# A change to a kernel

A Trainium2 kernel in raw Bass. Each change is traced through the code before it is run; then its result is given, and at the end why.

## The inputs

From the reference program:

~~~python
kernel_name = 'mk_adaln_d1_jaxref_r8_ad3f20'
_drawn_inputs = setup_inputs
def setup_inputs(seed: int=0):
    np.random.seed(seed)
    _w = jnp.asarray
    def _L0_attn_setup():
        import jax, jax.numpy as jnp
        import numpy as np
        NUM_HEADS = 16
        LN_EPS = 1e-05
        key = jax.random.key(seed)
        ks = jax.random.split(key, 5)
        B, S, E = (4, 128, 128)
        x = jax.random.normal(ks[0], (B, S, E), dtype=jnp.float32)
        Wq = jax.random.normal(ks[1], (E, E), dtype=jnp.float32) * E ** (-0.5)
        Wk = jax.random.normal(ks[2], (E, E), dtype=jnp.float32) * E ** (-0.5)
        Wv = jax.random.normal(ks[3], (E, E), dtype=jnp.float32) * E ** (-0.5)
        Wo = jax.random.normal(ks[4], (E, E), dtype=jnp.float32) * E ** (-0.5)
        gamma = jnp.ones((E,), dtype=jnp.float32)
        beta = jnp.zeros((E,), dtype=jnp.float32)
        return {'x': x, 'Wq': Wq, 'Wk': Wk, 'Wv': Wv, 'Wo': Wo, 'gamma': gamma, 'beta': beta}
    _L0_attn_in = _L0_attn_setup()
    def _L0_ffn_setup():
        import jax, jax.numpy as jnp
        import numpy as np
        E, K = (8, 2)
        key = jax.random.key(seed)
        ks = jax.random.split(key, 5)
        B, S, H, I = (2, 128, 128, 512)
        scale_h = 1.0 / np.sqrt(H)
        scale_i = 1.0 / np.sqrt(I)
        return {'hidden_states': jax.random.normal(ks[0], (B, S, H), jnp.float32), 'conf_w': jax.random.normal(ks[1], (E, H), jnp.float32) * 0.1 * scale_h, 'conf_b': jnp.zeros((E,), jnp.float32), 'gate_w': jax.random.normal(ks[2], (E, I, H), jnp.float32) * scale_h, 'up_w': jax.random.normal(ks[3], (E, I, H), jnp.float32) * scale_h, 'down_w': jax.random.normal(ks[4], (E, H, I), jnp.float32) * scale_i, 'wealth': jnp.ones((E,), jnp.float32)}
    _L0_ffn_in = _L0_ffn_setup()
    _L0_c = _w((lambda *s: np.random.randn(*s).astype(np.float32) * 0.05)(8, 128))
    _L0_wmod = _w((lambda *s: np.random.randn(*s).astype(np.float32) * 0.05)(128, 6 * 128) * 128 ** (-0.5))
    _d = {'L0_attn_x': _L0_attn_in['x'], 'L0_attn_Wq': _L0_attn_in['Wq'], 'L0_attn_Wk': _L0_attn_in['Wk'], 'L0_attn_Wv': _L0_attn_in['Wv'], 'L0_attn_Wo': _L0_attn_in['Wo'], 'L0_attn_gamma': _L0_attn_in['gamma'], 'L0_attn_beta': _L0_attn_in['beta'], 'L0_ffn_conf_w': _L0_ffn_in['conf_w'], 'L0_ffn_conf_b': _L0_ffn_in['conf_b'], 'L0_ffn_gate_w': _L0_ffn_in['gate_w'], 'L0_ffn_up_w': _L0_ffn_in['up_w'], 'L0_ffn_down_w': _L0_ffn_in['down_w'], 'L0_ffn_wealth': _L0_ffn_in['wealth'], 'L0_c': _L0_c, 'L0_wmod': _L0_wmod}
    _x0 = _d['L0_attn_x']
    _d['L0_attn_x'] = jax.random.normal(jax.random.fold_in(jax.random.key(seed), 1), (8, 512, 128), dtype=_x0.dtype)
    del _x0
    return _d
def setup_inputs(seed=0):
    import zlib
    import numpy as np
    out = dict(_drawn_inputs(seed))
    spreads = {'L0_attn_gamma': (1.0, 0.2),
     'L0_attn_beta': (0.0, 0.33),
     'L0_ffn_conf_b': (0.0, 0.1),
     'L0_ffn_wealth': (1.0, 0.2)}
    factors = {}
    for name, (base, spread) in spreads.items():
        noise = np.random.default_rng([zlib.crc32(name.encode()), seed]).standard_normal(out[name].shape)
        drawn = base * np.exp(spread * noise) if base else spread * noise
        out[name] = jnp.asarray(drawn.astype(out[name].dtype))
    for name, factor in factors.items():
        out[name] = (out[name] * factor).astype(out[name].dtype)
    return out
~~~

## The kernel

This version passes the check below. Parts that the changes do not touch are left out, as marked.

~~~python
# ... lines 1 to 3 stand in the diff
ALU = mybir.AluOpType
ACT = mybir.ActivationFunctionType
AX = mybir.AxisListType
F32 = mybir.dt.float32
BF16 = mybir.dt.bfloat16
I32 = mybir.dt.int32
P = 128
B = 8
S = 512
E = 128
H = 16
D = E // H
TB = S // P
G = 4
J = H // G
NT = B * TB
# ... lines 20 to 24 left out
STEPS = B * G
# ... lines 26 to 29 left out
UNITS = 10
NBANKS, TBANKS = 4, 2
CHUNKS = (0, 1, 3, 2)
NX = 8
FF = 512
FC = FF // P
REGION = B * S + P
ROW = 132
TOK = B * S
FTILES = (2 * TOK) // P + NX - 1
PAIR = 2 * TB
YROWS = 2 * TOK + 2 * NX * P + TB
XROWS = NX * REGION + NX * P
U = 6
# ... lines 44 to 49 stand in the diff
        return [(0, k, 3, 512)]
    if k < 8:
# ... lines 52 to 65 left out
def adaln_attention_moe(nc, x, cT, wmod, wqT, wkT, wvT, woT, gamma, beta,
# ... lines 67 to 69 left out
    xd = nc.dram_tensor("dispatched", [XROWS, ROW], F32, kind="Internal").ap()
    yd = nc.dram_tensor("expert_out", [YROWS, E], F32, kind="Internal").ap()
    with ExitStack() as ctx:
        def sb(name, shape, dt=F32):
            return ctx.enter_context(nc.sbuf_tensor(name, shape, dt))
        sems = {}
        def sem(name):
            sems[name] = ctx.enter_context(nc.semaphore(name))
            return sems[name]
        psN = ctx.enter_context(nc.psum_tensor("psN", [P, NBANKS, 512], F32))
        psT = ctx.enter_context(nc.psum_tensor("psT", [P, TBANKS, 512], F32))
        psO = ctx.enter_context(nc.psum_tensor("psO", [P, 512], F32))
        psM = ctx.enter_context(nc.psum_tensor("psM", [P, 512], F32))
        xall = sb("xall", [P, B, TB, E])
# ... lines 84 to 88 left out
        vaug = sb("vaug", [P, TB, H, 32])
# ... lines 90 to 97 left out
        on = sb("on", [P, TB, E])
        onn = sb("onn", [P, TB, E])
        lnT = sb("lnT", [P, S])
        proj = sb("proj", [P, TB, E])
# ... lines 102 to 110 left out
        stO = sb("stO", [P, TB, 6])
        mvO = sb("mvO", [P, TB, 2])
# ... lines 113 to 125 left out
        modbc = sb("modbc", [P, B, 4, E])
# ... lines 127 to 138 left out
        ones = sb("ones", [P, P])
        before_t = sb("before_t", [P, P])
        padtok = sb("padtok", [P, 2 * NX], I32)
        best1, best2, rank1, rank2, dbid, edbid, wsum, wfirst = (
# ... lines 143 to 145 left out
        rows = sb("rows", [P, TB, ROW])
        xn2 = sb("xn2", [P, TB, E])
        h2T = sb("h2T", [P, S])
        st2 = sb("st2", [P, TB, 6])
        mv2 = sb("mv2", [P, TB, 2])
        vare2 = sb("vare2", [P, TB])
        rstd2 = sb("rstd2", [P, TB])
        en = sb("en", [P, TB, NX])
        bids, masked_b, t2, t3, first, second, both = (
            sb(n, [P, TB, NX]) for n in ("bids", "masked_b", "t2", "t3", "first", "second", "both"))
        taken = sb("taken", [P, TB + 1, NX])
# ... lines 157 to 161 left out
        base = sb("base", [P, NX])
# ... lines 163 to 165 left out
        thr = sb("thr", [P, NT])
        jv_i = sb("jv_i", [P, FTILES], I32)
        jv = sb("jv", [P, FTILES])
        part_i = sb("part_i", [P, 1], I32)
        part = sb("part", [P, 1])
        ntile = sb("ntile", [P, NX])
# ... lines 172 to 177 stand in the diff
        dsc = [sb(f"dsc{i}", [P, 4]) for i in range(U)]
        dest = [sb(f"dest{i}", [P, 1], I32) for i in range(U)]
        ew_in, fc_in = sem("ew_in"), sem("fc_in")
# ... lines 181 to 190 stand in the diff
        xgT_full, xgT_ready, ew_ready, g_full, u_full, sg_ready, hh_ready = (
            sem("xgT_full"), sem("xgT_ready"), sem("ew_ready"), sem("g_full"), sem("u_full"), sem("sg_ready"),
            sem("hh_ready"))
        y_full, dsc_chain, y_ready = sem("y_full"), sem("dsc_chain"), sem("y_ready")
        y_out = [sem(f"y_out{i}") for i in range(U)]
        yp_in = [sem(f"yp_in{i}") for i in range(B)]
        second_ready, c2_chain, fin_ready = sem("second_ready"), sem("c2_chain"), sem("fin_ready")
        fin_out = sem("fin_out")
        c_in, wm_in, w_in = sem("c_in"), sem("wm_in"), sem("w_in")
        x_in = [sem(f"x_in{b}") for b in range(B)]
        zeroed, ident_ready, consts_ready, vaug_set = sem("zeroed"), sem("ident_ready"), sem("consts_ready"), sem("vaug_set")
# ... lines 202 to 216 left out
        t_full, exp_done, masked = sem("t_full"), sem("exp_done"), sem("masked")
        pv_done, oT_ready, og_full, og_rec, og_done = (
            sem("pv_done"), sem("oT_ready"), sem("og_full"), sem("og_rec"), sem("og_done"))
        so_chain, rso_chain, rso_ready, onn_ready = sem("so_chain"), sem("rso_chain"), sem("rso_ready"), sem("onn_ready")
        lnT_full, lnT_ready, wo_full, proj_ready, x1_ready = (
            sem("lnT_full"), sem("lnT_ready"), sem("wo_full"), sem("proj_ready"), sem("x1_ready"))
        out_done = sem("out_done")
        banks = [psN[:, i] for i in range(NBANKS)] + [psT[:, i] for i in range(TBANKS)]
        psG, psU, psX = banks[0:2], banks[2:4], banks[5][:, 0:P]
        psY = psO[:, 0:E]
        psF = banks[0:4]
        abs8, clamp8, sign8 = (probs[0:B, 1, i * 4 * E:(i + 1) * 4 * E].rearrange("p (i e) -> p i e", i=4)
# ... lines 229 to 235 stand in the diff
        space_q = [qst_all[:].rearrange("p g j s -> p (g j s)").bitcast(F32), 0]
        def carve(space, *shape):
# ... lines 238 to 245 left out
            return v.rearrange("p (" + " ".join(names) + ") -> p " + " ".join(names),
                               **dict(zip(names, shape)))
# ... lines 248 to 262 stand in the diff
              for b in range(B)]
        def slots_of(b):
            return slots_last if isinstance(b, int) and b == B - 1 else slots
        passed = {e: sem(f"passed_{e}") for e in ("sp", "pe", "dve", "pool")}
        def hold(name, eng, s, value):
            eng.wait_ge(s, value)
            if not isinstance(value, int):
                eng.sem_inc(passed[name], 1)
        def step_at(b, g, n):
            return b + (g + n) // G, (g + n) % G
        def has_earlier(b):
            return not (isinstance(b, int) and b == 0)
# ... lines 275 to 292 left out
        def _(sp):
# ... lines 294 to 344 left out
            for g in range(G):
                sp.wait_ge(consts_ready, g + 1)
# ... lines 347 to 349 left out
            def tile_in(i, u):
                j = U * i + u
                if not (isinstance(i, int) and i == 0):
                    hold("sp", sp, xgT_full, j - U + 1)
# ... lines 354 to 372 stand in the diff
                tile_in(TURNS - 1, u)
            pairs_in(sp, 0)
            for b in range(B):
                sp.wait_ge(fin_ready, b + 1)
                sp.dma_start(out[b].rearrange("(n p) e -> p n e", p=P), xall[:, b]).then_inc(fin_out, 16)
            sp.wait_ge(fin_out, 16 * B)
        @block.tensor
        def _(pe):
            bank = [None]
            def take(free=None):
                if bank[0] is not None:
                    pe.wait_ge(*bank[0])
                bank[0] = free
# ... lines 386 to 407 left out
            def values(b, g, c):
# ... lines 409 to 415 left out
                base, stride, _ = probs_block(blk)
# ... lines 417 to 422 left out
            def turn_values(b, g):
                take((og_done, 4 * b + g + 1))
                pe.wait_ge(oT_ready, 4 * b + g + 1)
                for n in range(TB):
                    mm = pe.transpose(psM[:, n * P:(n + 1) * P], oT[:, n * P:(n + 1) * P], identf[:])
                mm.then_inc(og_full, 1)
# ... lines 429 to 450 left out
            def turn_attn(b):
                take((lnT_ready, b + 1))
                pe.wait_ge(onn_ready, b + 1)
                for n in range(TB):
                    mm = pe.transpose(psM[:, n * P:(n + 1) * P], onn[:, n, :], identf[:])
                mm.then_inc(lnT_full, 1)
            def project_o(b):
                take((proj_ready, b + 1))
                for n in range(TB):
                    mm = pe.matmul(psM[:, n * P:(n + 1) * P], lnT[:, n * P:(n + 1) * P], wo[:], start=True, stop=True)
                mm.then_inc(wo_full, 1)
# ... lines 462 to 464 left out
            def turn_h(b):
                if h_bank(b) is psM:
                    take((h2T_ready, b + 1))
                pe.wait_ge(h2_ready, b + 1)
                for n in range(TB):
                    mm = pe.transpose(h_bank(b)[:, n * P:(n + 1) * P], rows_of(b)[:, n, 0:E], identf[:])
                mm.then_inc(h2T_full, 1)
            def experts(b):
# ... lines 473 to 481 left out
                mm.then_inc(z_full, 1)
            def rank(b):
                if h_bank(b) is psM:
                    take((r_chain, LINKS * b + 21))
                else:
                    pe.wait_ge(z_ready, b + 1)
                pe.wait_ge(taken_chain, 5 * b + 6)
# ... lines 489 to 494 stand in the diff
                        nat(*step_at(b, g, 2), k)
                    if k < UNITS:
# ... lines 497 to 526 left out
                            project_v(b + 1)
# ... lines 528 to 533 stand in the diff
            for i in range(2):
                mm = pe.matmul(psM[:, i * B:(i + 1) * B], wm[:, i * E:(i + 1) * E], csil[:], start=True, stop=True)
            mm.then_inc(modT_full, 1)
            take((mod8_chain, 1))
            pe.matmul(psM[0:B, :], csil[:], wm[:, 2 * E:6 * E], start=True, stop=True).then_inc(mod8_full, 1)
# ... lines 539 to 561 left out
            L = B - 1
# ... lines 563 to 579 stand in the diff
                if not (isinstance(i, int) and j == 0):
                    pe.wait_ge(xgT_ready, j)
                pe.transpose(psX, xg[u][:, 0:E], identf[:]).then_inc(xgT_full, 1)
            def gate_up(i, u):
# ... lines 584 to 593 left out
            def down(i, u):
# ... lines 595 to 601 left out
                                   start=(c == 0), stop=(c == FC - 1))
# ... lines 603 to 619 stand in the diff
        @block.scalar
        def _(act):
            act.wait_ge(c_in, 16)
            nc.scalar.activation(cse[:], cs[:], ACT.Exp, scale=-1.0).then_inc(c_exp, 1)
            def h_norm(b, tiles=range(TB)):
                if 0 in tiles:
                    act.wait_ge(rsr_ready, b + 1)
                    if has_earlier(b):
                        act.wait_ge(h2_ready, b)
# ... lines 629 to 643 left out
            def o_norm(b, tiles=range(TB)):
# ... lines 645 to 692 left out
            def keep_attn(b):
                act.wait_ge(lnT_full, b + 1)
                nc.scalar.activation(lnT[:], psM[:], ACT.Identity, scale=gam[:, 0:1], bias=bet[:, 0:1]
                                     ).then_inc(lnT_ready, 1)
# ... lines 697 to 699 left out
            def keep_h(b):
                act.wait_ge(h2T_full, b + 1)
                if has_earlier(b):
                    act.wait_ge(z_full, b)
                nc.scalar.activation(h2T[:], h_bank(b)[:], ACT.Copy).then_inc(h2T_ready, 1)
            def keep_z(b):
                act.wait_ge(z_full, b + 1)
                if has_earlier(b):
                    act.wait_ge(r_chain, LINKS * (b - 1) + 1 if isinstance(b, int) else LINKS * b)
                nc.scalar.activation(en[:].rearrange("p n e -> p (n e)"), h_bank(b)[:, 0:TB * NX], ACT.Exp, scale=-1.0
                                     ).then_inc(z_ready, 1)
            def exp_bids(b):
                act.wait_ge(r_chain, LINKS * b + 16)
                nc.scalar.activation(edbid[:], dbid[:], ACT.Exp).then_inc(ed_ready, 1)
# ... lines 714 to 757 left out
            for b in range(EARLY):
                keep_spread(b, psT[:, b % TBANKS])
            keep_max(0, 0)
            shift_in(1)
            high(1, q_full, qparts, q_hi)
# ... lines 763 to 776 stand in the diff
                if not (isinstance(i, int) and j < 2):
# ... lines 778 to 780 left out
            def silu(i, u):
                j, par = U * i + u, u % 2
                act.wait_ge(g_full, j + 1)
                if not (isinstance(i, int) and j < 2):
                    act.wait_ge(hh_ready, j - 1)
                nc.scalar.activation(sg[par], psG[par], ACT.Silu).then_inc(sg_ready, 1)
            def at(i, u):
                return i + u // U, u % U
            def turn(i, last=False):
                for u in range(LAST if last else U):
                    if not (last and u == LAST - 1):
                        keep_weights(*at(i, u + 1))
                    silu(i, u)
# ... lines 794 to 802 stand in the diff
            for b in range(B):
# ... lines 804 to 809 left out
        def _(dve):
# ... lines 811 to 819 left out
            def stats(src, s6, chain, tiles):
                for n in tiles:
                    V.bn_stats(s6[:, n, :], src[:, n, :]).then_inc(chain, 1)
            def mean_var(s6, m2, chain, b, used):
                if used is not None and has_earlier(b):
                    hold("dve", dve, used, b)
                hold("dve", dve, chain, 8 * b + 4)
                for n in range(TB):
                    V.bn_aggr(m2[:, n, :], s6[:, n, :]).then_inc(chain, 1)
            def norm(src, m2, rs, dst, done, tiles):
                for n in tiles:
                    last = V.tensor_scalar(dst[:, n, :], src[:, n, :], m2(n), rs(n), ALU.subtract, ALU.mult)
                if TB - 1 in tiles:
                    last.then_inc(done, 1)
# ... lines 834 to 870 left out
            def normalise(b, g):
# ... lines 872 to 880 left out
            def gate_out(b):
                dve.wait_ge(wo_full, b + 1)
                if not (isinstance(b, int) and b == 0):
                    dve.wait_ge(x1_ready, b)
                nc.vector.tensor_tensor(proj[:], psM[:].rearrange("p (n e) -> p n e", n=TB),
                                        modbc[:, b, 0:1, :].broadcast_to([P, TB, E]), ALU.mult).then_inc(proj_ready, 1)
            def h_stats(b, tiles):
                hold("dve", dve, x1_ready, b + 1)
                stats(xall[:, b], st2, sr_chain, tiles)
            def over(ap, shape):
                return ap.unsqueeze(2).broadcast_to(shape)
            grid = [P, TB, NX]
            def route(b, i):
                def done(n):
                    hold("dve", dve, r_chain, LINKS * b + n)
                def last(ins):
# ... lines 897 to 903 stand in the diff
                    last(V.reciprocal(t3[:], t2[:]))
                if i == 2:
                    done(2)
                    last(V.tensor_tensor(bids[:], t3[:], wealth_bc[:].unsqueeze(1).broadcast_to(grid), ALU.mult))
# ... lines 908 to 963 left out
            def step(b, g):
                for k in range(NAT):
# ... lines 966 to 1012 left out
                    if has_batch(b - 1):
                        if g == 1:
# ... lines 1015 to 1017 left out
                            if k == 3:
                                stats(on, stO, so_chain, (2, 3))
                            if k == 4:
# ... lines 1021 to 1031 stand in the diff
            nc.vector.tensor_copy(modT[:, 0, :], psM[:, 0:B]).then_inc(modT_ready, 1)
            dve.wait_ge(mod8_full, 1)
            nc.vector.tensor_copy(mod8[:].rearrange("p i e -> p (i e)"), psM[0:B, :]).then_inc(mod8_chain, 1)
# ... lines 1035 to 1051 left out
            for i in (0, 3):
                nc.vector.scalar_tensor_tensor(out=mod8[:, i, :], in0=sign8[:, i, :], scalar=-1.0, in1=clamp8[:, i, :],
                                               op0=ALU.add, op1=ALU.mult).then_inc(mod8_chain, 1)
            nc.vector.tensor_scalar_add(mod8[:, 2, :], mod8[:, 2, :], 1.0).then_inc(mod8_chain, 1)
            dve.wait_ge(mod8_chain, 10)
            nc.vector.nop().then_inc(mod8_ready, 1)
# ... lines 1058 to 1060 left out
            for dst, src in ((pri, pri_i), (base, base_i), (thr, thr_i), (jv, jv_i), (part, part_i), (tok, tok_i)):
                link(V.tensor_copy(dst[:], src[:]))
# ... lines 1063 to 1068 stand in the diff
            for k in range(NAT):
                maxima(0, 0, k)
# ... lines 1071 to 1078 left out
            residue(1, q_hi, qparts, qres, q_r1, q_parts)
            middle(1, qres, qparts, q_r1, q_mid)
# ... lines 1081 to 1136 stand in the diff
                if not (isinstance(i, int) and j < 2):
                    dve.wait_ge(u_full, j - 1)
                V.tensor_copy(xgT[par], psX).then_inc(xgT_ready, 1)
            def multiply(i, u):
# ... lines 1141 to 1145 left out
                V.tensor_tensor(hh[par], sg[par], psU[par], ALU.mult).then_inc(hh_ready, 1)
            def weights(i, u):
# ... lines 1148 to 1156 left out
                V.scalar_tensor_tensor(out=d[:, 1:2], in0=m[:, C_E0:C_E0 + 1], scalar=e, in1=m[:, C_W1:C_W1 + 1],
                                       op0=ALU.not_equal, op1=ALU.mult).then_inc(dsc_chain, 1)
                V.tensor_scalar(d[:, 2:3], m[:, C_E0:C_E0 + 1], e, float(TB), ALU.not_equal, ALU.mult).then_inc(dsc_chain, 1)
                dve.wait_ge(dsc_chain, 5 * j + 3)
                V.tensor_tensor(d[:, 3:4], d[:, 0:1], d[:, 1:2], ALU.add).then_inc(dsc_chain, 1)
                V.tensor_tensor(dest[u][:], d[:, 2:3], m[:, C_TOK:C_TOK + 1], ALU.add).then_inc(dsc_chain, 1)
            def weigh(i, u):
                j = U * i + u
                dve.wait_ge(y_full, j + 1)
                dve.wait_ge(dsc_chain, 5 * j + 5)
# ... lines 1167 to 1183 stand in the diff
            for b in range(B):
                dve.wait_ge(second_ready, b + 1)
                total = psF[b % len(psF)].rearrange("p (n e) -> p n e", n=TB)
                V.tensor_tensor(total, total, yp[b][:, 0], ALU.add).then_inc(c2_chain, 1)
# ... lines 1188 to 1191 left out
        def _(pool):
            gp = nc.gpsimd
# ... lines 1194 to 1226 left out
            def o_inv(b):
                inv_shift(mvO, vareO, rstdO, shiftO, so_chain, onn_ready, rso_chain, rso_ready, b)
            def h_inv(b):
                inv_shift(mv2, vare2, rstd2, shift2, sr_chain, xr_ready, rsr_chain, rsr_ready, b)
# ... lines 1231 to 1233 left out
            def mask(b, g, c):
                base, stride, units = probs_block(CHUNKS[c])
# ... lines 1236 to 1239 left out
            def add_attn(b):
                hold("pool", pool, proj_ready, b + 1)
                gp.tensor_tensor(xall[:, b], xall[:, b], proj[:], ALU.add).then_inc(x1_ready, 1)
            def h_scale(b):
                hold("pool", pool, xr_ready, b + 1)
# ... lines 1245 to 1257 stand in the diff
                    hold("pool", pool, taken_chain, 5 * b + 2 + n)
                    gp.tensor_tensor(taken[:, n + 1], taken[:, n], both[:, n], ALU.add).then_inc(taken_chain, 1)
            def scatter(b, tiles):
                hold("pool", pool, r_chain, LINKS * (b + 1))
                for n in tiles:
                    for k in range(2):
                        gp.indirect_dma_start(xd[:, :], bass.IndirectOffsetOnAxis(ap=slots_of(b)[:, k, n:n + 1], axis=0),
                                              rows_of(b)[:, n, :], None).then_inc(dispatched, 16)
# ... lines 1266 to 1294 left out
            gp.affine_select(out=rowsel, in_=rowsel, compare_op=ALU.not_equal, fill=1.0, base=0,
                             pattern=[[-1, B], [0, P]], channel_multiplier=1).then_inc(mod8_ready, 1)
            gp.memset(vaug[:], 0.0).then_inc(vaug_set, 1)
# ... lines 1298 to 1303 stand in the diff
                             pattern=[[1, P]], channel_multiplier=-1).then_inc(f_const, 1)
            gp.iota(pri_i[:], pattern=[[-1, NX]], base=NX, channel_multiplier=0)
            gp.iota(base_i[:], pattern=[[REGION, NX]], base=0, channel_multiplier=0)
# ... lines 1307 to 1311 left out
            gp.iota(padtok[:], pattern=[[P, 2 * NX]], base=2 * TOK, channel_multiplier=1).then_inc(f_const, 1)
            low(0, qres, qparts, q_mid, q_parts)
            low(0, kres, kparts, k_mid, k_parts)
# ... lines 1315 to 1335 stand in the diff
                send(TURNS - 1, u)
            for b in range(B):
                pool.wait_ge(c2_chain, 2 * b + 2)
                gp.tensor_tensor(xall[:, b], xall[:, b], yp[b][:, 0], ALU.add).then_inc(fin_ready, 1)
# ... lines 1340 to 1372 left out
~~~

## The check

Each version is built for the chip and then run in the instruction-level simulator with its race detector on. The run must end, and the outputs must be finite and agree with the reference within bounds. A version can fail by a data race, a semaphore race, a deadlock, NaN or inf, wrong values, a read of memory that it has not written, or a refusal by the build. The simulator fills memory that was never written with NaN and refuses most reads of bytes that still belong to an earlier tile.

## Change 1, to the kernel above

~~~diff
--- before.py
+++ after.py
@@ -1,3 +1,4 @@
+import math
 from contextlib import ExitStack
 import concourse.bass as bass
 from concourse import mybir
@@ -44,6 +45,11 @@
 TURNS = -(-FTILES // U)
 LAST = FTILES - U * (TURNS - 1)
 LINKS = 27
+HEAD = 5
+FULL_B = 5
+N1 = U * HEAD
+N2 = FTILES - N1
+assert N1 * P <= 2 * S * FULL_B - NX * (P - 1)
 C_TOK, C_E0, C_W0, C_W1 = 128, 129, 130, 131
 def nat_blocks(k):
     if k < 4:
@@ -172,6 +178,14 @@
         cums = [sb(f"cums{i}", [P, 4 + NX]) for i in range(2)]
         counts = sb("counts", [P, NX])
         padslots = sb("padslots", [P, NX], I32)
+        full_base = sb("full_base", [P, NX])
+        nfull = sb("nfull", [P, NX])
+        nhead = sb("nhead", [P, NX + 1])
+        passed_by = sb("passed_by", [P, N2 * NX])
+        tile_used = sb("tile_used", [P, N2])
+        tile_row = sb("tile_row", [P, N2])
+        minus_z = sb("minus_z", [P, TB * NX])
+        euler = sb("euler", [P, TB * NX])
         tile_e = sb("tile_e", [P, FTILES])
         tile_row_i = sb("tile_row_i", [P, FTILES], I32)
         tile_w_i = sb("tile_w_i", [P, FTILES], I32)
@@ -181,10 +195,11 @@
         f_zero, f_const, f_chain = sem("f_zero"), sem("f_const"), sem("f_chain")
         sr_chain, rsr_chain, rsr_ready, xr_ready = sem("sr_chain"), sem("rsr_chain"), sem("rsr_ready"), sem("xr_ready")
         h2_chain, h2_ready, h2T_full, h2T_ready = sem("h2_chain"), sem("h2_ready"), sem("h2T_full"), sem("h2T_ready")
-        z_full, z_ready = sem("z_full"), sem("z_ready")
+        z_full, z_ready, z_minus, euler_set = sem("z_full"), sem("z_ready"), sem("z_minus"), sem("euler_set")
         taken_chain = sem("taken_chain")
         r_chain, ed_ready, slot_full, count_full = (
             sem("r_chain"), sem("ed_ready"), sem("slot_full"), sem("count_full"))
+        head_counted = sem("head_counted")
         dispatch_ready, tiles_ready, dispatched, pads_out = (
             sem("dispatch_ready"), sem("tiles_ready"), sem("dispatched"), sem("pads_out"))
         xg_in = [sem(f"xg_in{i}") for i in range(U)]
@@ -229,7 +244,6 @@
                                for i in range(3))
         wm = probs[:, 0, 0:6 * E]
         rowsel = down_w[0:B, NX - 2:NX].rearrange("p e c f -> p (e c f)").rearrange("p (b t) -> p b t", b=B)
-        space_v = [vaug[:].rearrange("p n h c -> p (n h c)"), 0]
         space_p = [probs[:, 1, :], 0]
         space_w = [probs[:, 0, :], 0]
         space_k = [kst_all[:].rearrange("p g j s -> p (g j s)").bitcast(F32), 0]
@@ -248,15 +262,13 @@
         sg, hh = ([carve(space_p, FF) for _ in range(2)] for _ in range(2))
         ew = [carve(space_w, 2, FF) for _ in range(2)]
         xgT = [carve(space_p, P) for _ in range(2)]
-        passed_by, passed_n = (carve(space_p, FTILES, NX) for _ in range(2))
-        over_thr = carve(space_v, NX, NT)
-        tile_used, tile_row = (carve(space_v, FTILES) for _ in range(2))
+        over_thr = passed_by[:, 0:NX * NT].rearrange("p (e i) -> p e i", e=NX)
         xg = [carve(space_k, ROW) for _ in range(U)]
         ysb = [carve(space_k, E) for _ in range(U)]
         padrows = carve(space_q, 2 * NX, ROW)
         rows_last = carve(space_k, TB, ROW)
         def h_bank(b):
-            return psN[:, 0] if isinstance(b, int) and b == B - 2 else psM
+            return psT[:, 0] if isinstance(b, int) and b == B - 2 else psM
         def rows_of(b):
             return rows_last if isinstance(b, int) and b == B - 1 else rows
         yp = [probs[:, b // 4, b % 4 * 2 * TB * E:(b % 4 + 1) * 2 * TB * E].rearrange("p (k n e) -> p k n e", k=2, n=TB)
@@ -354,19 +366,26 @@
                     hold("sp", sp, dsc_chain, 5 * (j - U + 1))
                 row = sp.value_load(tile_row_i[0:1, bass.ds(j, 1)], min_val=0, max_val=XROWS - P)
                 sp.dma_start(xg[u], xd[bass.ds(row, P), :]).then_inc(xg_in[u], 16)
-            sp.wait_ge(dispatch_ready, 1)
-            sp.dma_start(xd[NX * REGION:XROWS, :].rearrange("(n p) c -> p n c", p=P), padrows[:, NX:, :]
-                         ).then_inc(pads_out, 16)
-            sp.wait_ge(dispatch_ready, 2)
-            for e in range(NX):
+            def pads_out_of(e):
+                if e == 0:
+                    sp.wait_ge(dispatch_ready, 1)
+                    sp.dma_start(xd[NX * REGION:XROWS, :].rearrange("(n p) c -> p n c", p=P), padrows[:, NX:, :]
+                                 ).then_inc(pads_out, 16)
+                    sp.wait_ge(dispatch_ready, 2)
                 row = sp.value_load(padslots[0:1, e:e + 1], min_val=0, max_val=XROWS - P)
                 sp.dma_start(xd[bass.ds(row, P), :], padrows[:, e, :]).then_inc(pads_out, 16)
+            sp.wait_ge(dispatched, 16 * 2 * TB * FULL_B)
+            sp.wait_ge(t_full, UNITS * (STEPS - 2))
+            sp.wait_ge(tiles_ready, 1)
+            for j in range(N1):
+                tile_in(*divmod(j, U))
+                if N1 - 7 <= j < N1 - 3:
+                    pads_out_of(2 * (j - N1 + 7))
+                    pads_out_of(2 * (j - N1 + 7) + 1)
             sp.wait_ge(pads_out, 16 * (1 + NX))
-            sp.wait_ge(tiles_ready, 1)
+            sp.wait_ge(tiles_ready, 2)
             sp.wait_ge(dispatched, 16 * 2 * NT)
-            for u in range(U):
-                tile_in(0, u)
-            with sp.Fori(1, TURNS - 1) as i:
+            with sp.Fori(HEAD, TURNS - 1) as i:
                 for u in range(U):
                     tile_in(i, u)
             for u in range(LAST):
@@ -489,6 +508,14 @@
                 pe.matmul(h_bank(b)[:, 0:TB * NX], before_t[:], both[:].rearrange("p n e -> p (n e)"), start=True, stop=False)
                 pe.matmul(h_bank(b)[:, 0:TB * NX], ones[:], taken[:, 0:TB].rearrange("p n e -> p (n e)"),
                           start=False, stop=True).then_inc(slot_full, 1)
+            def count_head():
+                take((head_counted, 1))
+                pe.wait_ge(taken_chain, 5 * FULL_B + 1)
+                pe.matmul(psM[:, 0:NX], ones[:], taken[:, TB], start=True, stop=True).then_inc(count_full, 1)
+            def count_all():
+                take()
+                pe.wait_ge(taken_chain, 5 * B + 1)
+                pe.matmul(psM[:, 0:NX], ones[:], taken[:, TB], start=True, stop=True).then_inc(count_full, 1)
             def step(b, g):
                 for k in range(NAT):
                     if there(b, g, 2):
@@ -528,6 +555,8 @@
                     if has_batch(b - 1):
                         if g == 2 and k == 7:
                             project_o(b - 1)
+                    if (b, g, k) == (B - 1, 0, 6):
+                        count_head()
             pe.wait_ge(wm_in, 16)
             pe.wait_ge(c_silu, 1)
             take((modT_ready, 1))
@@ -563,17 +592,25 @@
             turn_values(L, 2)
             for c in range(1, TB):
                 values(L, 3, c)
-            turn_values(L, 3)
-            turn_attn(L)
-            turn_h(L - 1)
-            project_o(L)
-            experts(L - 1)
-            turn_h(L)
-            rank(L - 1)
-            experts(L)
-            rank(L)
-            take()
-            pe.matmul(psM[:, 0:NX], ones[:], taken[:, TB], start=True, stop=True).then_inc(count_full, 1)
+            def between(j):
+                if j == 0:
+                    turn_values(L, 3)
+                if j == 3:
+                    turn_attn(L)
+                    turn_h(L - 1)
+                if j == 4:
+                    project_o(L)
+                if j == 5:
+                    experts(L - 1)
+                if j == 9:
+                    turn_h(L)
+                if j == 10:
+                    rank(L - 1)
+                    experts(L)
+                if j == 15:
+                    rank(L)
+                if j == 17:
+                    count_all()
             def turn_in(i, u):
                 j, par = U * i + u, u % 2
                 pe.wait_ge(xg_in[u], 16 * (i + 1))
@@ -603,17 +640,23 @@
                 mm.then_inc(y_full, 1)
             def at(i, u):
                 return i + u // U, u % U
-            def turn(i, first=False, last=False):
+            def turn(i, last=False):
                 for u in range(LAST if last else U):
                     if not (last and u == LAST - 1):
                         turn_in(*at(i, u + 1))
                     gate_up(i, u)
-                    if not (first and u < 1):
-                        down(*at(i, u - 1))
+                    down(*at(i, u - 1))
             pe.wait_ge(tiles_ready, 1)
+            pe.wait_ge(exp_done, UNITS * STEPS)
             turn_in(0, 0)
-            turn(0, first=True)
-            with pe.Fori(1, TURNS - 1) as i:
+            for j in range(N1):
+                turn_in(*divmod(j + 1, U))
+                gate_up(*divmod(j, U))
+                between(j)
+                if j > 0:
+                    down(*divmod(j - 1, U))
+            pe.wait_ge(tiles_ready, 2)
+            with pe.Fori(HEAD, TURNS - 1) as i:
                 turn(i)
             turn(TURNS - 1, last=True)
             down(TURNS - 1, LAST - 1)
@@ -763,14 +806,17 @@
             all_steps(step)
             h_norm(B - 2, (2, 3))
             keep_values(B - 1, 3)
-            o_norm(B - 1)
-            keep_attn(B - 1)
-            keep_h(B - 2)
-            keep_z(B - 2)
-            exp_bids(B - 2)
-            keep_h(B - 1)
-            keep_z(B - 1)
-            exp_bids(B - 1)
+            L = B - 1
+            def between(j):
+                if j == 2:
+                    o_norm(L)
+                if j == 3:
+                    keep_attn(L)
+                    keep_h(L - 1)
+                if j == 7:
+                    h_norm(L)
+                if j == 9:
+                    keep_h(L)
             def keep_weights(i, u):
                 j, par = U * i + u, u % 2
                 e = act.value_load(tile_w_i[0:1, bass.ds(j, 1)], min_val=0, max_val=NX - 1)
@@ -794,9 +840,15 @@
             nc.scalar.preload_act_table(ACT.Silu)
             act.wait_ge(ew_in, 16 * 12)
             act.wait_ge(tiles_ready, 1)
+            act.wait_ge(pv_done, TB * (STEPS - 1))
             keep_weights(0, 0)
-            turn(0)
-            with act.Fori(1, TURNS - 1) as i:
+            for j in range(N1):
+                if j == N1 - 1:
+                    act.wait_ge(tiles_ready, 2)
+                keep_weights(*divmod(j + 1, U))
+                silu(*divmod(j, U))
+                between(j)
+            with act.Fori(HEAD, TURNS - 1) as i:
                 turn(i)
             turn(TURNS - 1, last=True)
             pairs_in(act, 1)
@@ -897,7 +949,7 @@
                     ins.then_inc(r_chain, 1)
                 slot = h_bank(b)[:, 0:TB * NX].rearrange("p (n e) -> p n e", n=TB)
                 if i == 0:
-                    hold("dve", dve, z_ready, b + 1)
+                    dve.wait_ge(z_ready, b + 1)
                     last(V.tensor_scalar_add(t2[:], en[:], 1.0))
                 if i == 1:
                     done(1)
@@ -1021,11 +1073,62 @@
                                 mean_var(stO, mvO, so_chain, b - 1, onn_ready)
                         if g == 2 and k == 8:
                             gate_out(b - 1)
+                    if (b, g, k) == (B - 1, 0, 7):
+                        dve.wait_ge(count_full, 1)
+                        V.tensor_tensor(counts[:], psM[:, 0:NX], full_base[:], ALU.subtract).then_inc(head_counted, 1)
+                    if (b, g, k) == (B - 1, 2, 4):
+                        dve.wait_ge(head_counted, 1)
+                        tiles_of(nfull)
+                        running(nfull)
+                    if (b, g, k) == (B - 1, 2, 6):
+                        head_shares()
+                    if (b, g, k) == (B - 1, 2, 9):
+                        table(slice(0, N1), nfull, None)
+                        V.nop().then_inc(tiles_ready, 1)
+                    if (b, g, k) == (B - 1, 3, 6):
+                        dve.wait_ge(t_full, UNITS * (STEPS - 1))
+                        link(V.memset(padrows[:, :, 0:C_E0], 0.0))
+                        link(V.memset(padrows[:, :, C_E0], -1.0))
+                        link(V.memset(padrows[:, :, C_W0:], 0.0))
+                        V.tensor_copy(padrows[:, :, C_TOK], padtok[:]).then_inc(dispatch_ready, 1)
             links = [0]
             def link(ins):
                 ins.then_inc(f_chain, 1)
                 links[0] += 1
                 dve.wait_ge(f_chain, links[0])
+            def tiles_of(n):
+                link(V.tensor_tensor(over_thr, over(counts[:], [P, NX, NT]), thr[:].unsqueeze(1).broadcast_to([P, NX, NT]),
+                                     ALU.is_gt))
+                link(V.tensor_reduce(n[:], over_thr, axis=AX.X, op=ALU.add))
+            def running(n):
+                link(V.tensor_copy(cums[0][:, 4:], n[:, 0:NX]))
+                a, c = cums
+                for sh in (1, 2, 4):
+                    link(V.tensor_tensor(c[:, 4:], a[:, 4:], a[:, 4 - sh:4 + NX - sh], ALU.add))
+                    a, c = c, a
+            def head_shares():
+                own = nhead[:, 0:NX]
+                link(V.tensor_tensor(own, nfull[:], cums[1][:, 4:], ALU.subtract))
+                link(V.tensor_scalar(own, own, float(N1), 0.0, ALU.add, ALU.max))
+                link(V.tensor_tensor(own, own, nfull[:], ALU.min))
+            def table(js, n, first):
+                w = js.stop - js.start
+                wide = [P, w, NX]
+                v = passed_by[:, 0:w * NX].rearrange("p (j e) -> p j e", e=NX)
+                used, row = tile_used[:, 0:w], tile_row[:, 0:w]
+                link(V.tensor_tensor(v, over(jv[:, 0:w], wide), cums[1][:, 4:].unsqueeze(1).broadcast_to(wide), ALU.is_ge))
+                link(V.tensor_reduce(tile_e[:, js], v, axis=AX.X, op=ALU.add))
+                link(V.tensor_tensor(v, v, n[:].unsqueeze(1).broadcast_to(wide), ALU.mult))
+                link(V.tensor_reduce(used, v, axis=AX.X, op=ALU.add))
+                if first is None:
+                    link(V.tensor_tensor(used, jv[:, 0:w], used, ALU.subtract))
+                else:
+                    link(V.scalar_tensor_tensor(out=used, in0=jv[:, 0:w], scalar=first, in1=used, op0=ALU.add,
+                                                op1=ALU.subtract))
+                link(V.tensor_scalar(row, tile_e[:, js], float(REGION), None, ALU.mult))
+                link(V.scalar_tensor_tensor(out=tile_row_i[:, js], in0=used, scalar=float(P), in1=row,
+                                            op0=ALU.mult, op1=ALU.add))
+                link(V.tensor_scalar(tile_w_i[:, js], tile_e[:, js], float(NX - 1), None, ALU.min))
             x_stats(0)
             dve.wait_ge(modT_full, 1)
             nc.vector.tensor_scalar_add(modT[:, 1, :], psM[:, B:2 * B], 1.0).then_inc(c_chain, 1)
@@ -1063,6 +1166,10 @@
             link(V.tensor_scalar(part0[:], part[:], 0.0, None, ALU.is_equal))
             link(V.tensor_scalar(taken[:, TB], base[:], part0[:, 0:1], None, ALU.mult))
             V.nop().then_inc(taken_chain, 1)
+            link(V.tensor_scalar_add(full_base[:], base[:], float(P) - 0.5))
+            link(V.memset(cums[0][:, 0:4], 0.0))
+            link(V.memset(cums[1][:, 0:4], 0.0))
+            link(V.memset(nhead[:, NX:], 0.0))
             dve.wait_ge(fc_in, 48)
             for b in range(1, 4):
                 x_stats(b)
@@ -1081,56 +1188,62 @@
             all_steps(step)
             L = B - 1
             normalise(L, 2)
-            normalise(L, 3)
-            hold("dve", dve, og_done, 4 * B)
-            stats(on, stO, so_chain, range(TB))
-            mean_var(stO, mvO, so_chain, L, onn_ready)
-            gate_out(L)
-            dve.wait_ge(proj_ready, B)
-            V.tensor_tensor(xall[:, L], xall[:, L], proj[:], ALU.add).then_inc(x1_ready, 1)
-            h_stats(L, range(TB))
-            mean_var(st2, mv2, sr_chain, L, rsr_ready)
-            for i in range(8):
-                route(L - 1, i)
-            dve.wait_ge(rsr_chain, 3 * B)
-            norm(xall[:, L], lambda n: mv2[:, n, 0:1], lambda n: rstd2[:, n:n + 1], xn2, xr_ready, range(TB))
-            dve.wait_ge(xr_ready, B)
-            V.tensor_tensor(xn2[:], xn2[:], modbc[:, L, 2:3, :].broadcast_to([P, TB, E]), ALU.mult).then_inc(h2_chain, 1)
-            dve.wait_ge(h2_chain, B)
-            V.tensor_tensor(rows_of(L)[:, :, 0:E], xn2[:], modbc[:, L, 1:2, :].broadcast_to([P, TB, E]), ALU.add).then_inc(h2_ready, 1)
-            for i in range(8, LINKS):
-                route(L - 1, i)
-            link(V.memset(padrows[:, :, 0:C_E0], 0.0))
-            link(V.memset(padrows[:, :, C_E0], -1.0))
-            link(V.memset(padrows[:, :, C_W0:], 0.0))
-            V.tensor_copy(padrows[:, :, C_TOK], padtok[:]).then_inc(dispatch_ready, 1)
-            for i in range(LINKS):
-                route(L, i)
-            dve.wait_ge(count_full, 1)
-            link(V.tensor_copy(padslots[:], psM[:, 0:NX]))
-            V.nop().then_inc(dispatch_ready, 1)
-            link(V.tensor_tensor(counts[:], psM[:, 0:NX], base[:], ALU.subtract))
-            link(V.tensor_tensor(over_thr, over(counts[:], [P, NX, NT]), thr[:].unsqueeze(1).broadcast_to([P, NX, NT]),
-                                 ALU.is_gt))
-            link(V.tensor_reduce(ntile[:], over_thr, axis=AX.X, op=ALU.add))
-            link(V.memset(cums[0][:, 0:4], 0.0))
-            link(V.memset(cums[1][:, 0:4], 0.0))
-            link(V.tensor_copy(cums[0][:, 4:], ntile[:]))
-            a, c = cums
-            for sh in (1, 2, 4):
-                link(V.tensor_tensor(c[:, 4:], a[:, 4:], a[:, 4 - sh:4 + NX - sh], ALU.add))
-                a, c = c, a
-            wide = [P, FTILES, NX]
-            link(V.tensor_tensor(passed_by, over(jv[:], wide), a[:, 4:].unsqueeze(1).broadcast_to(wide), ALU.is_ge))
-            link(V.tensor_reduce(tile_e[:], passed_by, axis=AX.X, op=ALU.add))
-            link(V.tensor_tensor(passed_n, passed_by, ntile[:].unsqueeze(1).broadcast_to(wide), ALU.mult))
-            link(V.tensor_reduce(tile_used, passed_n, axis=AX.X, op=ALU.add))
-            link(V.tensor_tensor(tile_used, jv[:], tile_used, ALU.subtract))
-            link(V.tensor_scalar(tile_row, tile_e[:], float(REGION), None, ALU.mult))
-            link(V.scalar_tensor_tensor(out=tile_row_i[:], in0=tile_used, scalar=float(P), in1=tile_row,
-                                        op0=ALU.mult, op1=ALU.add))
-            link(V.tensor_scalar(tile_w_i[:], tile_e[:], float(NX - 1), None, ALU.min))
-            V.nop().then_inc(tiles_ready, 1)
+            def z_negate(b):
+                dve.wait_ge(z_full, b + 1)
+                V.tensor_scalar(minus_z[:], h_bank(b)[:, 0:TB * NX], -1.0, None, ALU.mult).then_inc(z_minus, 1)
+            def ahead(j):
+                if j == 5:
+                    gate_out(L)
+                    dve.wait_ge(proj_ready, B)
+                    V.tensor_tensor(xall[:, L], xall[:, L], proj[:], ALU.add).then_inc(x1_ready, 1)
+                if j == 6:
+                    z_negate(L - 1)
+                    h_stats(L, range(TB))
+                    mean_var(st2, mv2, sr_chain, L, rsr_ready)
+                if j == 7:
+                    for i in range(5):
+                        route(L - 1, i)
+                if j == 8:
+                    for i in range(5, 10):
+                        route(L - 1, i)
+                if j == 9:
+                    for i in range(10, 16):
+                        route(L - 1, i)
+                if j == 11:
+                    z_negate(L)
+                    for i in range(16, LINKS):
+                        route(L - 1, i)
+                if j == 12:
+                    for i in range(5):
+                        route(L, i)
+                if j == 13:
+                    for i in range(5, 10):
+                        route(L, i)
+                if j == 14:
+                    for i in range(10, 16):
+                        route(L, i)
+                if j == 16:
+                    for i in range(16, LINKS):
+                        route(L, i)
+                if j == 18:
+                    dve.wait_ge(count_full, 2)
+                    link(V.tensor_copy(padslots[:], psM[:, 0:NX]))
+                    V.nop().then_inc(dispatch_ready, 1)
+                    link(V.tensor_tensor(counts[:], psM[:, 0:NX], base[:], ALU.subtract))
+                    tiles_of(ntile)
+                if j == 19:
+                    link(V.tensor_tensor(nfull[:], ntile[:], nhead[:, 0:NX], ALU.subtract))
+                    running(nfull)
+                    link(V.tensor_tensor(nfull[:], ntile[:], nhead[:, 1:], ALU.subtract))
+                if j == 20:
+                    table(slice(N1, FTILES), nfull, nhead[:, 0:1])
+                    V.nop().then_inc(tiles_ready, 1)
+            def behind(j):
+                if j == 0:
+                    normalise(L, 3)
+                    dve.wait_ge(og_done, 4 * B)
+                    stats(on, stO, so_chain, range(TB))
+                    mean_var(stO, mvO, so_chain, L, onn_ready)
             def keep_tile(i, u):
                 j, par = U * i + u, u % 2
                 dve.wait_ge(xgT_full, j + 1)
@@ -1167,17 +1280,23 @@
                 V.tensor_scalar(ysb[u], psY, dsc[u][:, 3:4], None, ALU.mult).then_inc(y_ready, 1)
             def at(i, u):
                 return i + u // U, u % U
-            def turn(i, first=False, last=False):
+            def turn(i, last=False):
                 for u in range(LAST if last else U):
                     if not (last and u == LAST - 1):
                         keep_tile(*at(i, u + 1))
                     multiply(i, u)
-                    if not (first and u < 1):
-                        weigh(*at(i, u - 1))
+                    weigh(*at(i, u - 1))
                     weights(i, u)
             keep_tile(0, 0)
-            turn(0, first=True)
-            with dve.Fori(1, TURNS - 1) as i:
+            for j in range(N1):
+                keep_tile(*divmod(j + 1, U))
+                ahead(j)
+                multiply(*divmod(j, U))
+                behind(j)
+                if j > 0:
+                    weigh(*divmod(j - 1, U))
+                weights(*divmod(j, U))
+            with dve.Fori(HEAD, TURNS - 1) as i:
                 turn(i)
             turn(TURNS - 1, last=True)
             weigh(TURNS - 1, LAST - 1)
@@ -1245,13 +1364,15 @@
                 gp.tensor_tensor(xn2[:], xn2[:], modbc[:, b, 2:3, :].broadcast_to([P, TB, E]), ALU.mult).then_inc(h2_chain, 1)
             def h_shift(b):
                 hold("pool", pool, h2_chain, b + 1)
-                if has_earlier(b):
+                if has_earlier(b) and rows_of(b) is rows:
                     hold("pool", pool, dispatched, 16 * 2 * TB * b)
                 gp.tensor_tensor(rows_of(b)[:, :, 0:E], xn2[:], modbc[:, b, 1:2, :].broadcast_to([P, TB, E]), ALU.add).then_inc(h2_ready, 1)
             def count(b):
                 if has_earlier(b):
                     hold("pool", pool, slot_full, b)
                 hold("pool", pool, taken_chain, 5 * b + 1)
+                if b == FULL_B:
+                    pool.wait_ge(count_full, 1)
                 gp.tensor_copy(taken[:, 0], taken[:, TB]).then_inc(taken_chain, 1)
                 hold("pool", pool, r_chain, LINKS * b + 15)
                 for n in range(TB):
@@ -1298,6 +1419,7 @@
             hold("pool", pool, vaug_set, 1)
             gp.memset(vaug[:, :, :, D:D + 1], 1.0).then_inc(vaug_set, 1)
             gp.memset(onesrow[:], 1.0).then_inc(f_const, 1)
+            gp.memset(euler[:], math.e).then_inc(euler_set, 1)
             gp.memset(ones[:], 1.0).then_inc(f_zero, 1)
             pool.wait_ge(f_zero, 1)
             gp.affine_select(out=before_t[:], in_=ones[:], compare_op=ALU.is_ge, fill=0.0, base=-1,
@@ -1315,21 +1437,52 @@
             x_inv(slice(1, 2), 2)
             low(1, qres, qparts, q_mid, q_parts)
             all_steps(step)
-            scatter(B - 3, (2, 3))
-            o_inv(B - 1)
-            h_scale(B - 2)
-            h_shift(B - 2)
-            h_inv(B - 1)
-            count(B - 2)
-            scatter(B - 2, (0, 1, 2))
-            count(B - 1)
-            scatter(B - 2, (3,))
-            scatter(B - 1, range(TB))
+            L = B - 1
+            scatter(L - 2, (2, 3))
+            h_scale(L - 1)
+            o_inv(L)
+            h_shift(L - 1)
+            def exp_z(b):
+                pool.wait_ge(z_minus, b - L + 2)
+                pool.wait_ge(euler_set, 1)
+                if b == L - 1:
+                    pool.wait_ge(r_chain, LINKS * (b - 1) + 1)
+                gp.tensor_tensor(en[:].rearrange("p n e -> p (n e)"), euler[:], minus_z[:], ALU.pow).then_inc(z_ready, 1)
+            def exp_dbid(b):
+                pool.wait_ge(r_chain, LINKS * b + 16)
+                gp.tensor_tensor(edbid[:], euler[:, 0:TB], dbid[:], ALU.pow).then_inc(ed_ready, 1)
+            def ahead(j):
+                if j == 4:
+                    exp_z(L - 1)
+                if j == 5:
+                    h_inv(L)
+                if j == 6:
+                    h_scale(L)
+                    h_shift(L)
+                if j == 8:
+                    exp_dbid(L - 1)
+                    count(L - 1)
+                if j == 10:
+                    exp_z(L)
+                    scatter(L - 1, (0,))
+                if j == 11:
+                    scatter(L - 1, (1,))
+                if j == 12:
+                    scatter(L - 1, (2,))
+                if j == 13:
+                    exp_dbid(L)
+                    count(L)
+                    scatter(L - 1, (3,))
+                if 16 <= j < 16 + TB:
+                    scatter(L, (j - 16,))
             def send(i, u):
                 hold("pool", pool, y_ready, U * i + u + 1)
                 gp.indirect_dma_start(yd[:, :], bass.IndirectOffsetOnAxis(ap=dest[u][:, 0:1], axis=0),
                                       ysb[u], None).then_inc(y_out[u], 16)
-            with pool.Fori(0, TURNS - 1) as i:
+            for j in range(N1):
+                ahead(j)
+                send(*divmod(j, U))
+            with pool.Fori(HEAD, TURNS - 1) as i:
                 for u in range(U):
                     send(i, u)
             for u in range(LAST):
~~~

### Trace

1. The hunks, in the diff's order.
- Constants: HEAD=5, FULL_B=5, N1=30, N2=FTILES-30, plus an assert.
- Buffers: own tensors for `passed_by`, `tile_used`, `tile_row`, `nhead`, `minus_z`, `euler`. `over_thr` becomes a view of `passed_by`. `space_v` is dropped.
- Semaphores: `z_minus`, `euler_set`, `head_counted` are new.
- `h_bank(6)` moves from psN bank 0 to psT bank 0.
- SP: tiles 0..29 load after `dispatched`>=640, `t_full`>=300 and `tiles_ready` 1; the pad writes are interleaved.
- PE: `count_head`, `count_all`, and the tail of batches 6 and 7 in `between(j)`.
- ACT: the tail is interleaved; `keep_z` and `exp_bids` for 6 and 7 go.
- DVE: two-part tables, `padrows` written at (7,3,6), the tail in `ahead`/`behind`.
- Pool: `count` waits on `count_full`; `exp_z`, `exp_dbid`, `h_scale(7)` and `h_shift(7)` are here; the `dispatched` hold goes for batch 7.

2. Sizes. FTILES = 64+7 = 71, TURNS = 12, LAST = 5, N2 = 41. The assert reads 3840 <= 5120-1016 = 4104. The unrolled part covers tiles 0..29, the Fori turns 5..10 cover 30..65, and the last turn 66..70. `passed_by` has 328 columns; `over_thr` needs 256 and the tables 240 and 328. Growth is about 2 KB per partition; the total cannot be formed.

3. Head table. `full_base` = base+127.5, so "counts > 128i" counts floor(count/128), provided `thr` holds multiples of 128. `running` goes cums0→cums1→cums0→cums1, and `table` reads `cums[1]`. `head_shares` gives min(max(30 - earlier, 0), nfull). At least 32 full tiles exist, so the shares sum to 30.

4. Second table. For tile j of expert e the index inside the expert should be j - Σ(k<e)(ntile-nhead) + nhead[e]. The code has j + nhead[0] - Σ(k<e)(ntile[k]-nhead[k+1]), which is equal. `nhead[:, NX:]` is zeroed early. Past the end, e = 8 and the index is j minus the remaining tiles, at least 34, hence 0..6, inside the eight spare tiles. The values agree.

5. Do early loads read rows not yet written? Full tiles contain only rows of batches 0..4, 40 scatters × 16 = 640. Could batch 5's increments fill that count? `rows` is one buffer, and `h_shift(5)` holds on `dispatched` 640 before writing it, so scatter(5) cannot start earlier. Later scatters and pad rows hit other rows of `xd`. Closed by that hold.

6. `xg` lies in `kst_all` while scores may still run. `xg` takes 792 floats, `ysb` ends at 1560, `rows_last` at 2088. The declaration is left out. With one slot of 1024 floats per g, `xg` sits in slot 0, last read by step (7,0), and `t_full`>=300 covers (7,1). `padrows` takes 2112 floats, slots 0 to 2, and waits for 310, through (7,2). `ysb` and `rows_last` are written only after PE has passed `exp_done` 320. The two thresholds fit this layout.

7. `probs`. `keep_weights(0)` writes `probs[:, 0]` after `pv_done` 124, through step 30; step 31 would use the other half by parity, though those lines are left out. `xgT`, `sg` and `hh` lie in `probs[:, 1]`. Does `keep_tile(0)` overwrite operands of `values(L,3,c)`? It waits `xgT_full` 1, from a transpose issued after those matmuls, and the Trainium skill's TensorE page states that matmuls complete in program order. Closed.

8. PSUM. psG/psU are psN banks 0..3, psX is psT bank 1, so psT bank 0 is free for batch 6; PE waits `exp_done` 320 before any tile. psO: `down(0)` runs at j=1, after `turn_values(L,3)` waited `oT_ready` 32. psM: every user goes through `take`; `count_head` is freed by `head_counted`, `count_all` first waits rank(7)'s `r_chain` 210.

9. Deadlock, trips 0..7. PE between(0) waits `oT_ready` from DVE behind(0), which needs only the earlier gate_up(0) and silu(0). `o_inv(7)` on Pool needs behind(0)'s statistics; ACT `o_norm` at 2 needs that; PE `turn_attn` at 3, ACT `keep_attn` and `keep_h(6)` at 3, PE `project_o` at 4, DVE `gate_out` at 5, PE `experts(6)` at 5, DVE `z_negate(6)` at 6. Pool stalls at 4 on `z_minus` 1; DVE 6 needs no send beyond the early ones. Pool 5 takes `sr_chain` from DVE 6; ACT 7 normalises; Pool 6 scales; DVE 7 takes `z_ready` 7 from Pool 4. No cycle.

10. Trips 8..20. Pool 8 waits `r_chain` 178 from DVE 9, while DVE's `weigh(8)` needs only send(2). PE 10 `rank(6)` waits `taken_chain` 36 from Pool 8, and `experts(7)` waits ACT 9, which waits PE 9 and Pool 6. DVE 11 waits `z_full` 8 from PE 10; Pool 10 then gives `z_ready` 8 for DVE 12. Pool 13 needs DVE 14, which needs sends up to 7. PE 15 needs `taken_chain` 41 from Pool 13. PE 17 feeds DVE 18, and DVE 20 posts `tiles_ready` 2, needed at 29. SP stops at tile 23 on `dispatch_ready` 2 from DVE 18; tiles through 19 are already loaded. No cycle.

11. Two engines now increment `z_ready` and `ed_ready`. `exp_z(6)` waits `r_chain` 136, reached after route(5,0) consumed `z_ready` 6. `exp_dbid(6)` waits 178, after route(5). The producers are ordered. `minus_z` is rewritten at DVE 11 after `z_ready` 7; `en` is rewritten at Pool 10 after the `r_chain` 178 wait covered route(6,0). Each reuse has its edge.

12. `count(5)` waits `count_full` 1, posted at PE (7,0,6). Its wait is `taken_chain` 26 = 1+5·5, complete after count(4). Pool must not hold back anything PE needs before that point; Pool's step order is left out. `b == FULL_B` and `(b, g, k) == (B-1, ...)` are met only if b is an int there; `all_steps` is left out too. `k == 9` exists, since `if k < UNITS` inside `range(NAT)` implies NAT above 10.

13. `h_shift(7)` drops its hold: `rows_last` is separate from `rows`, and slots differ too, so scatter(6,(3,)) after count(7) is safe. `euler` is full fp32, written by a memset with `euler_set` waited; e to the power -z is finite. The operands of `pow` are SBUF, so GpSimd's lack of PSUM access is respected, `z_negate` having moved the data out. The Trainium skill does not say whether GpSimd offers `pow`.

14. Weighing: no printed line shows a failure. The riskiest new access is the early read of `xd` into `xg`, closed by the `dispatched` 640 and `t_full` 300 waits. Residual risk lies in the hidden step order around count(5) and the slot layout of `kst_all`. The forecast is that the version passes.

Verdict before the run: it passes the check (chance of passing: 75 in 100).

### Result

The version passed the check. It also gave the right result on a Trainium2 chip.

## Why change 1 passed

A near version deadlocked:

~~~text
DeadlockException: Deadlock detected!
simulate(): machine quiescent with 14 timeline(s) still parked — deadlock:
  Core 0: PL waits for an instruction of its own.
  The program has branches, so an instruction said to be still to come may never run.
  Core 0: PL is stuck at I-12746 (TensorTensor, kernel.py:1369): dispatched (Sem125) is 768 and must be >= 896. PL I-12783 (DMACopy, kernel.py:1385) would add 16, but comes 20 instructions after this wait, on the same engine; 15 more instructions would add to it.
[cut]
~~~

From that version to this one:

~~~diff
--- before.py
+++ after.py
@@ -1365,5 +1365,5 @@
             def h_shift(b):
                 hold("pool", pool, h2_chain, b + 1)
-                if has_earlier(b):
+                if has_earlier(b) and rows_of(b) is rows:
                     hold("pool", pool, dispatched, 16 * 2 * TB * b)
                 gp.tensor_tensor(rows_of(b)[:, :, 0:E], xn2[:], modbc[:, b, 1:2, :].broadcast_to([P, TB, E]), ALU.add).then_inc(h2_ready, 1)
~~~

Pool runs in program order. `h_shift(L)` is called in `ahead(6)`. `scatter(L - 1, ...)` follows only at trips 10 to 13. For batch 7 the old hold asks `dispatched` for 16·2·4·7 = 896. Batches 0 to 5 supply 6·128 = 768, and the eight scatters of batch 6 supply the missing 128. Those scatters stand after the wait on the same engine, so the wait can never be met.

The near version's message shows this: `dispatched` is 768 and must reach 896, the first adding DMACopy comes 20 instructions later on Pool, and 15 more would follow. That makes 16 scatters, eight each for batches 6 and 7.

The line `if has_earlier(b) and rows_of(b) is rows:` skips the hold for batch 7. Skipping is sound because the hold guards reuse of `rows`, which pending scatters may still read. Batch 7 writes `rows_last`, carved from `space_k`, so batch 6's rows stay intact. Batch 6 keeps its hold of 768, since it writes `rows` and batch 5's scatters precede it. Before the change DVE wrote `rows_of(L)` with no `dispatched` hold, so moving this work to Pool brought the hold with it.

The deciding rule comes from the code and the message.

The trace in hindsight. Step 13 reached the deciding line and gave the right reason why the hold may go: separate `rows_last`. It did not compute 896 against 768, and step 9's deadlock walk never tested that hold, so the need for its removal went unseen. Step 9 has one false link: it takes `oT_ready` for PE's `between(0)` from DVE's `behind(0)`. `turn_values(L, 3)` fills `psM` after that wait, posts `og_full`, and has `psM` freed by `og_done`, which `behind(0)` awaits right after `normalise(L, 3)`. So `behind(0)` follows `between(0)`, and `oT_ready` fits ACT's earlier `keep_values(B - 1, 3)`, whose body is left out. The corrected link makes no cycle. Steps 6 and 7 rested on left-out layout and parity. Step 12 left open whether b is an int there, and inferred NAT from a partly printed loop. The result settles that both special cases work, that the build accepts Pool's `pow`, and that no space limit is hit. The correct chip run supports `pow` there too.

To carry over. When work moves to an engine through a helper that holds on a semaphore, compute that hold for the moved batch and check that its increments do not come later on the same engine; drop it if the written buffer differs from the one it guards and nothing else relies on that hold, as step 5 does for batch 5.
